# A change to a kernel

A Trainium2 kernel in raw Bass. Each change is traced through the code before it is run; then its result is given, and at the end why.

## The reference

~~~python
import numpy as np
import jax
import jax.numpy as jnp
def _softmax(x, axis=-1):
    return jax.nn.softmax(x, axis=axis)
def _gelu(x):
    return jax.nn.gelu(x, approximate=True)
def _silu(x):
    return jax.nn.silu(x)
def _sigmoid(x):
    return jax.nn.sigmoid(x)
def _layernorm(x, axis=-1, eps=1e-5):
    m = jnp.mean(x, axis=axis, keepdims=True)
    v = jnp.var(x, axis=axis, keepdims=True)
    return (x - m) / jnp.sqrt(v + eps)
def _scatter_add(tgt, idx, src, axis=0):
    return tgt.at[idx].add(src)
def _segment_sum(src, seg, n):
    return jax.ops.segment_sum(src, seg, n)
kernel_name = 'mk_adj_resnorm_d1_adj_64_16c427'
def setup_inputs(seed: int = 0):
    np.random.seed(seed)
    _w = jnp.asarray
    def _rec_inputs():
        import jax
        import jax.numpy as jnp
        _gk = jax.random.key(seed)
        x = -9.806e-05 + 1 * jax.random.normal(jax.random.fold_in(_gk, 1), (8192, 64), jnp.float32)
        _a = jax.random.bernoulli(jax.random.fold_in(_gk, 2), 0.00195312, (8192, 8192))
        _a = jnp.logical_or(_a, jnp.swapaxes(_a, -1, -2))
        _a = jnp.logical_or(_a, jnp.eye(8192, dtype=bool))
        _af = _a.astype(jnp.float32)
        adj = _af
        return x, adj
    x, adj = _rec_inputs()
    def _L0_gnn_setup():
        import jax, jax.numpy as jnp
        import numpy as np
        N, D_IN, D_OUT = (8192, 64, 64)
        MAX_NEIGH = 100
        DECAY = 0.5
        key = jax.random.key(seed)
        k1, k2, k3, k4 = jax.random.split(key, 4)
        stdv = 1.0 / np.sqrt(D_OUT)
        inputs = {'input': jax.random.normal(k1, (N, D_IN), dtype=jnp.float32), 'adj': jax.random.randint(k2, (N, N), 0, 2).astype(jnp.float32), 'weight': jax.random.uniform(k3, (D_IN, D_OUT), minval=-stdv, maxval=stdv, dtype=jnp.float32), 'bias': jax.random.uniform(k4, (D_OUT,), minval=-stdv, maxval=stdv, dtype=jnp.float32)}
        return inputs
    _L0_gnn_all = _L0_gnn_setup()
    _L0_gnn_in = {k: v for k, v in _L0_gnn_all.items() if k in ('weight', 'bias', )}
    del _L0_gnn_all
    return {
        "x": x,
        "adj": adj,
        "L0_gnn_weight": _L0_gnn_in["weight"],
        "L0_gnn_bias": _L0_gnn_in["bias"],
    }
def reference(x, adj, L0_gnn_weight, L0_gnn_bias):
    import jax
    import jax.numpy as jnp
    def _L0_gnn_ref(input, adj, weight, bias):
        import jax, jax.numpy as jnp
        import numpy as np
        N, D_IN, D_OUT = (8192, 64, 64)
        MAX_NEIGH = 100
        DECAY = 0.5
        support = input @ weight
        mask = (adj != 0).astype(support.dtype)
        rank = jnp.cumsum(mask, axis=1)
        deg = rank[:, -1:]
        k = jnp.minimum(deg, float(MAX_NEIGH))
        pos = rank - (deg - k)
        w = mask * jnp.where(pos > 0, DECAY ** (k - pos), 0.0)
        out = w @ support + bias
        return out
    x = _layernorm(x + _L0_gnn_ref(x, adj, L0_gnn_weight, L0_gnn_bias), axis=-1)
    return x
_drawn_inputs = setup_inputs
def setup_inputs(seed=0):
    import zlib
    import numpy as np
    out = dict(_drawn_inputs(seed))
    spreads = {}
    factors = {}
    for name, (base, spread) in spreads.items():
        noise = np.random.default_rng([zlib.crc32(name.encode()), seed]).standard_normal(out[name].shape)
        drawn = base * np.exp(spread * noise) if base else spread * noise
        out[name] = jnp.asarray(drawn.astype(out[name].dtype))
    for name, factor in factors.items():
        out[name] = (out[name] * factor).astype(out[name].dtype)
    return out
~~~

## The kernel

This version passes the check below.

~~~python
def bass_decayed_graph_layernorm(nc, x, adj, weight, bias, out):
    from contextlib import ExitStack
    import concourse.bass as bass
    from concourse import mybir
    fp32, bf16, u16 = mybir.dt.float32, mybir.dt.bfloat16, mybir.dt.uint16
    ALU = mybir.AluOpType
    ACT = mybir.ActivationFunctionType
    P = 128
    N, D = x.shape
    BLOCKS = N // P
    CHAINS = 2
    RUN = 4 * P
    ROWS = CHAINS * RUN
    TILES = ROWS // P
    SLABS = N // ROWS
    GROUP = 4
    RING = 4
    PASS = GROUP * RING
    PASSES = BLOCKS // PASS
    GROUPS = SLABS * BLOCKS // GROUP
    PARTS = 3
    PER_BANK = 2
    BANKS = TILES // PER_BANK
    MAX_NEIGH = 100
    OWN = 128
    SCALE = 2.0 ** (127 - MAX_NEIGH)
    EPS = 1e-5
    NORM_STEPS = 22
    PREP = 8
    PREPS = BLOCKS // PREP
    with ExitStack() as ctx:
        def sb(name, shape, dt):
            return ctx.enter_context(nc.sbuf_tensor(name, shape, dt))
        def pb(name, shape, dt):
            return ctx.enter_context(nc.psum_tensor(name, shape, dt))
        def sem(name):
            return ctx.enter_context(nc.semaphore(name))
        adj_ring = [sb(f"adj_ring{r}", [P, TILES, GROUP * P], fp32) for r in range(RING)]
        x_rows = sb("x_rows", [P, BLOCKS, D], fp32)
        x_bias = sb("x_bias", [P, BLOCKS, D], fp32)
        w_sb = sb("w_sb", [D, D], fp32)
        bias_sb = sb("bias_sb", [P, D], fp32)
        ident_f = sb("ident_f", [P, P], fp32)
        ident_b = sb("ident_b", [P, P], bf16)
        after = sb("after", [P, P], bf16)
        rest = sb("rest", [P, P], bf16)
        zeros = sb("zeros", [P, RUN], bf16)
        x_turned = sb("x_turned", [D, 2, PREP * P], fp32)
        sup_f = sb("sup_f", [P, 2, PREP * D], fp32)
        left_f = sb("left_f", [P, 2, PREP * D], fp32)
        support = sb("support", [P, BLOCKS, PARTS, D], bf16)
        mask = [sb(f"mask{i}", [P, ROWS], bf16) for i in range(4)]
        wts = [[sb(f"wts{c}_{i}", [P, RUN], bf16) for i in range(2)] for c in range(CHAINS)]
        sums = sb("sums", [P, TILES, PARTS, D], fp32)
        weight_bias = sb("weight_bias", [P, 1], fp32)
        y = sb("y", [P, TILES, D], fp32)
        y2 = sb("y2", [P, TILES, D], fp32)
        halves = sb("halves", [P, TILES, D // 2], fp32)
        mean = sb("mean", [P, TILES], fp32)
        inv = sb("inv", [P, TILES], fp32)
        one_dth = sb("one_dth", [P, TILES], fp32)
        eps = sb("eps", [P, TILES], fp32)
        minus_half = sb("minus_half", [P, TILES], fp32)
        result = sb("result", [P, TILES, D], fp32)
        turned = [pb(f"turned{i}", [P, ROWS], bf16) for i in range(2)]
        count = [pb(f"count{c}", [P, RUN], fp32) for c in range(CHAINS)]
        acc = [pb(f"acc{b}", [P, RUN], fp32) for b in range(BANKS)]
        consts_made = sem("consts_made")
        const_steps = sem("const_steps")
        small_loaded = sem("small_loaded")
        x_loaded = sem("x_loaded")
        x_transposed = sem("x_transposed")
        x_copied = sem("x_copied")
        sup_summed = sem("sup_summed")
        sup_copied = sem("sup_copied")
        sup_steps = sem("sup_steps")
        sup_split = sem("sup_split")
        adj_loaded = [sem(f"adj_loaded{r}") for r in range(RING)]
        block_turned = sem("block_turned")
        mask_ready = sem("mask_ready")
        counted = [sem(f"counted{c}") for c in range(CHAINS)]
        wts_ready = [sem(f"wts_ready{c}") for c in range(CHAINS)]
        slab_summed = sem("slab_summed")
        sums_copied = sem("sums_copied")
        norm_steps = sem("norm_steps")
        stored = sem("stored")
        block = ctx.enter_context(nc.Block())
        @block.sync
        def _(sp):
            sp.dma_start(w_sb[:, :], weight).then_inc(small_loaded, 16)
            sp.dma_start(bias_sb[:, :], bias.rearrange("(a d) -> a d", a=1).broadcast_to([P, D]))\
              .then_inc(small_loaded, 16)
            sp.dma_start(x_rows[:, :, :], x.rearrange("(t p) d -> p t d", p=P)).then_inc(x_loaded, 16)
            adj_tiles = adj.rearrange("(s t p) c -> s p t c", p=P, t=TILES)
            def load(r, slab, first_col):
                return sp.dma_start(adj_ring[r][:, :, :],
                             adj_tiles[bass.ds(slab, 1), :, :, bass.ds(first_col, GROUP * P)]
                             .rearrange("s p t c -> (s p) t c")).then_inc(adj_loaded[r], 16)
            def load_pass(slab, q):
                turned_before = sp.snap((slab * PASSES + q) * PASS - PASS)
                last_col = sp.snap(N - q * (PASS * P))
                for r in range(RING):
                    last_turned = sp.to_reg(turned_before + (r + 1) * GROUP)
                    load(r, slab, last_col - (r + 1) * (GROUP * P)).wait_op(
                        block_turned, last_turned, "sem-ge")
            for r in range(RING):
                load(r, 0, N - (r + 1) * (GROUP * P))
            with sp.Fori(1, PASSES) as q:
                load_pass(0, q)
            with sp.Fori(1, SLABS) as slab:
                with sp.Fori(0, PASSES) as q:
                    load_pass(slab, q)
        @block.gpsimd
        def _(pool):
            pool.memset(ident_f[:, :], 0.0).then_inc(const_steps, 1)
            pool.memset(after[:, :], 0.0).then_inc(const_steps, 1)
            pool.memset(rest[:, :], -1.0).then_inc(const_steps, 1)
            pool.memset(zeros[:, :], 0.0).then_inc(const_steps, 1)
            pool.memset(minus_half[:, :], -0.5).then_inc(const_steps, 1)
            pool.memset(one_dth[:, :], 1.0 / D).then_inc(const_steps, 1)
            pool.memset(eps[:, :], EPS).then_inc(const_steps, 1)
            pool.wait_ge(const_steps, 7)
            pool.affine_select(out=ident_f[:, :], in_=ident_f[:, :], compare_op=ALU.not_equal, fill=1.0,
                               base=0, pattern=[[-1, P]], channel_multiplier=1).then_inc(const_steps, 1)
            pool.affine_select(out=after[:, :], in_=after[:, :], compare_op=ALU.is_ge, fill=-1.0,
                               base=0, pattern=[[1, P]], channel_multiplier=-1).then_inc(const_steps, 1)
            pool.affine_select(out=rest[:, :], in_=rest[:, :], compare_op=ALU.is_ge, fill=0.0,
                               base=0, pattern=[[1, P]], channel_multiplier=-1).then_inc(const_steps, 1)
            pool.wait_ge(const_steps, 10)
            pool.affine_select(out=after[:, :], in_=after[:, :], compare_op=ALU.not_equal,
                               fill=float(OWN), base=0, pattern=[[-1, P]], channel_multiplier=1)\
                .then_inc(const_steps, 1)
            pool.affine_select(out=rest[:, :], in_=rest[:, :], compare_op=ALU.not_equal,
                               fill=-1.0 - OWN, base=0, pattern=[[-1, P]], channel_multiplier=1)\
                .then_inc(const_steps, 1)
            pool.tensor_copy(ident_b[:, :], ident_f[:, :]).then_inc(const_steps, 1)
            pool.wait_ge(const_steps, 13)
            pool.memset(y[:, :, :], 0.0).then_inc(consts_made, 1)
            pool.wait_ge(small_loaded, 32)
            pool.wait_ge(x_loaded, 16)
            pool.tensor_tensor(x_bias[:, :, :], x_rows[:, :, :],
                               bias_sb[:, :].rearrange("p (a d) -> p a d", a=1).broadcast_to([P, BLOCKS, D]),
                               ALU.add).then_inc(norm_steps, 1)
            out_tiles = out.rearrange("(s t p) d -> s p t d", p=P, t=TILES)
            def spread(a):
                return a.rearrange("p (t a) -> p t a", a=1).broadcast_to([P, TILES, D])
            def add_halves(total, values, step):
                half = D // 2
                while half > 1:
                    step(pool.tensor_tensor(halves[:, :, 0:half], values[:, :, 0:half],
                                            values[:, :, half:2 * half], ALU.add))
                    values, half = halves, half // 2
                step(pool.tensor_tensor(total[:, :].rearrange("p (t a) -> p t a", a=1), values[:, :, 0:1],
                                        values[:, :, 1:2], ALU.add))
            def norm(slab):
                before = pool.snap(slab * NORM_STEPS + 1)
                steps = [0]
                def step(instruction):
                    instruction.then_inc(norm_steps, 1)
                    steps[0] += 1
                    pool.wait_ge(norm_steps, before + steps[0])
                pool.wait_ge(norm_steps, before)
                pool.wait_ge(sums_copied, (slab + 1) * BANKS)
                step(pool.tensor_tensor(y[:, :, :], sums[:, :, 2, :], sums[:, :, 1, :], ALU.add))
                step(pool.tensor_tensor(y[:, :, :], y[:, :, :], sums[:, :, 0, :], ALU.add))
                step(pool.tensor_tensor(y[:, :, :], y[:, :, :], x_bias[:, bass.ds(slab * TILES, TILES), :],
                                        ALU.add))
                add_halves(mean, y, step)
                step(pool.tensor_tensor(mean[:, :], mean[:, :], one_dth[:, :], ALU.mult))
                step(pool.tensor_tensor(y[:, :, :], y[:, :, :], spread(mean[:, :]), ALU.subtract))
                step(pool.tensor_tensor(y2[:, :, :], y[:, :, :], y[:, :, :], ALU.mult))
                add_halves(inv, y2, step)
                step(pool.tensor_tensor(inv[:, :], inv[:, :], one_dth[:, :], ALU.mult))
                step(pool.tensor_tensor(inv[:, :], inv[:, :], eps[:, :], ALU.add))
                step(pool.tensor_tensor(inv[:, :], inv[:, :], minus_half[:, :], ALU.pow))
                step(pool.tensor_tensor(result[:, :, :], y[:, :, :], spread(inv[:, :]), ALU.mult))
                assert steps[0] == NORM_STEPS
                pool.dma_start(out_tiles[bass.ds(slab, 1), :, :, :].rearrange("s p t d -> (s p) t d"),
                               result[:, :, :]).then_inc(stored, 16)
                pool.wait_ge(stored, (slab + 1) * 16)
            with pool.Fori(0, SLABS) as slab:
                norm(slab)
        @block.scalar
        def _(act):
            for s in range(PREPS):
                for h in range(2):
                    act.wait_ge(x_transposed, 2 * s + h + 1)
                    if h == 0 and s >= 2:
                        act.wait_ge(sup_summed, s - 1)
                    act.activation(x_turned[:, s % 2, h * RUN:(h + 1) * RUN], acc[h][0:D, :], ACT.Copy)\
                       .then_inc(x_copied, 1)
                act.wait_ge(sup_summed, s + 1)
                if s >= 2:
                    act.wait_ge(sup_split, s - 1)
                act.activation(sup_f[:, s % 2, :], acc[2 + s % 2][:, :], ACT.Copy, scale=SCALE)\
                   .then_inc(sup_copied, 1)
                act.activation(support[:, s * PREP:(s + 1) * PREP, 0, :],
                               acc[2 + s % 2][:, :].rearrange("p (t d) -> p t d", d=D), ACT.Copy, scale=SCALE)\
                   .then_inc(sup_copied, 1)
            def weigh(c, k, done):
                act.wait_ge(counted[c], done + (k + 1))
                act.activation(wts[c][k % 2][:, :].bitcast(u16), count[c][:, :], ACT.Relu,
                               scale=128.0, bias=weight_bias[:, 0:1]).then_inc(wts_ready[c], 1)
            with act.Fori(0, SLABS) as slab:
                with act.Fori(0, PASSES) as q:
                    done = act.snap((slab * PASSES + q) * PASS)
                    for k in range(PASS):
                        for c in range(CHAINS):
                            weigh(c, k, done)
                act.wait_ge(slab_summed, slab + 1)
                act.wait_ge(norm_steps, slab * NORM_STEPS + 1)
                for b in range(BANKS):
                    act.activation(sums[:, b * PER_BANK:(b + 1) * PER_BANK, :, :],
                                   acc[b][:, 0:PER_BANK * PARTS * D]
                                   .rearrange("p (t s d) -> p t s d", t=PER_BANK, s=PARTS),
                                   ACT.Copy).then_inc(sums_copied, 1)
        @block.vector
        def _(dve):
            dve.memset(weight_bias[:, :], 128.0 * (MAX_NEIGH - OWN)).then_inc(consts_made, 1)
            for s in range(PREPS):
                tiles = support[:, s * PREP:(s + 1) * PREP, :, :]
                f = sup_f[:, s % 2, :].rearrange("p (t d) -> p t d", d=D)
                left = left_f[:, s % 2, :].rearrange("p (t d) -> p t d", d=D)
                dve.wait_ge(sup_copied, 2 * s + 2)
                dve.tensor_tensor(left, f, tiles[:, :, 0, :], ALU.subtract).then_inc(sup_steps, 1)
                dve.wait_ge(sup_steps, 2 * s + 1)
                dve.tensor_copy(tiles[:, :, 1, :], left).then_inc(sup_steps, 1)
                dve.wait_ge(sup_steps, 2 * s + 2)
                dve.tensor_tensor(tiles[:, :, 2, :], left, tiles[:, :, 1, :], ALU.subtract)\
                   .then_inc(sup_split, 1)
            with dve.Fori(0, SLABS * PASSES) as step:
                done = dve.snap(step * PASS)
                for k in range(PASS):
                    dve.wait_ge(block_turned, done + (k + 1))
                    dve.tensor_scalar(mask[k % 4][:, :], turned[k % 2][:, :], 0.0, None, ALU.not_equal)\
                       .then_inc(mask_ready, 1)
        @block.tensor
        def _(pe):
            mm = nc.tensor.matmul
            pe.wait_ge(consts_made, 2)
            pe.wait_ge(small_loaded, 32)
            pe.wait_ge(x_loaded, 16)
            def turn_x(s):
                for h in range(2):
                    if s >= 1:
                        pe.wait_ge(x_copied, 2 * s - 1 + h)
                    for t in range(PREP // 2):
                        last = nc.tensor.transpose(acc[h][0:D, t * P:(t + 1) * P],
                                                   x_rows[:, s * PREP + h * (PREP // 2) + t, :],
                                                   ident_f[:, :])
                    last.then_inc(x_transposed, 1)
            turn_x(0)
            for s in range(PREPS):
                if s + 1 < PREPS:
                    turn_x(s + 1)
                pe.wait_ge(x_copied, 2 * s + 2)
                if s >= 2:
                    pe.wait_ge(sup_copied, 2 * s - 2)
                for t in range(PREP):
                    last = mm(acc[2 + s % 2][:, t * D:(t + 1) * D], x_turned[:, s % 2, t * P:(t + 1) * P],
                              w_sb[:, :], start=True, stop=True)
                last.then_inc(sup_summed, 1)
            def turn(k, loads, first):
                r, b = k // GROUP % RING, k % GROUP
                if first == 0 and b == 0:
                    pe.wait_ge(adj_loaded[r], loads)
                upper = adj_ring[r][:, :, :].bitcast(bf16)
                col = (GROUP - 1 - b) * 2 * P
                for t in range(first, first + TILES // 2):
                    last = nc.tensor.transpose(turned[k % 2][:, t * P:(t + 1) * P],
                                               upper[:, t, col + 1:col + 2 * P:2], ident_b[:, :])
                if first:
                    last.then_inc(block_turned, 1)
            def count_after(c, k, done):
                if c == 0:
                    pe.wait_ge(mask_ready, done + (k + 1))
                mm(count[c][:, :], after[:, :], mask[k % 4][:, c * RUN:(c + 1) * RUN], start=False,
                   stop=True, skip_group_check=True).then_inc(counted[c], 1)
            def count_rest_and_add_up(c, k, done, blk):
                pe.wait_ge(wts_ready[c], done + (k + 1))
                mm(count[c][:, :], rest[:, :], mask[k % 4][:, c * RUN:(c + 1) * RUN], start=False,
                   stop=True, skip_group_check=True)
                for t in range(RUN // P):
                    tile = c * (RUN // P) + t
                    at = tile % PER_BANK * PARTS * D
                    last = mm(acc[tile // PER_BANK][:, at:at + PARTS * D], wts[c][k % 2][:, t * P:(t + 1) * P],
                              support[:, bass.ds(blk, 1), :, :].rearrange("p b s d -> p (b s d)"),
                              start=False, stop=True, skip_group_check=True)
                return last
            def start_slab(slab):
                for c in range(CHAINS):
                    last = mm(count[c][:, :], zeros[:, 0:P], zeros[:, :], start=True, stop=True,
                              skip_group_check=True)
                if slab is not None:
                    last.then_inc(slab_summed, 1)
                    pe.wait_ge(sums_copied, slab * BANKS)
                else:
                    pe.wait_ge(sup_copied, 2 * PREPS)
                for b in range(BANKS):
                    mm(acc[b][:, :], zeros[:, 0:P], zeros[:, :], start=True, stop=True, skip_group_check=True)
            def one_pass(slab, q, final=False):
                n = pe.snap(slab * PASSES + q)
                done = pe.snap(n * PASS)
                loads = pe.snap((n + 1) * 16)
                first_blk = pe.snap((BLOCKS - 1) - q * PASS)
                def ahead(k, first):
                    if k < PASS:
                        turn(k, loads, first)
                    elif not final:
                        turn(k - PASS, loads + 16, first)
                count_after(0, 0, done)
                for k in range(PASS):
                    blk = pe.snap(first_blk - k)
                    ahead(k + 2, 0)
                    count_after(1, k, done)
                    count_rest_and_add_up(0, k, done, blk)
                    ahead(k + 2, TILES // 2)
                    if k + 1 < PASS:
                        count_after(0, k + 1, done)
                    last = count_rest_and_add_up(1, k, done, blk)
                return last
            for k in range(2):
                for first in (0, TILES // 2):
                    turn(k, 16, first)
            pe.wait_ge(sup_split, PREPS)
            start_slab(None)
            with pe.Fori(0, SLABS - 1) as slab:
                with pe.Fori(0, PASSES) as q:
                    one_pass(slab, q)
                start_slab(slab + 1)
            with pe.Fori(0, PASSES - 1) as q:
                one_pass(SLABS - 1, q)
            one_pass(SLABS - 1, PASSES - 1, final=True).then_inc(slab_summed, 1)
def kernel(**inputs):
    import concourse.bacc as bacc
    import numpy as np
    from concourse import mybir
    from concourse.bass_utils import run_bass_kernel_spmd
    nc = bacc.Bacc("TRN2", target_bir_lowering=False, num_devices=1)
    arrays, args = {}, []
    for name in ("x", "adj", "L0_gnn_weight", "L0_gnn_bias"):
        a = np.ascontiguousarray(inputs[name])
        arrays[f"in_{name}"] = a
        args.append(nc.dram_tensor(f"in_{name}", a.shape, mybir.dt.from_np(a.dtype), kind="ExternalInput").ap())
    args.append(nc.dram_tensor("out_0", inputs["x"].shape, mybir.dt.float32, kind="ExternalOutput").ap())
    bass_decayed_graph_layernorm(nc, *args)
    return run_bass_kernel_spmd(nc, [arrays], core_ids=[0]).results[0]["out_0"]
~~~

## The check

Each version is built for the chip and then run in the instruction-level simulator with its race detector on. The run must end, and the outputs must be finite and agree with the reference within bounds. A version can fail by a data race, a semaphore race, a deadlock, NaN or inf, wrong values, a read of memory that it has not written, or a refusal by the build. The simulator fills memory that was never written with NaN and refuses most reads of bytes that still belong to an earlier tile.

## Change 1, to the kernel above

~~~diff
--- before.py
+++ after.py
@@ -1,23 +1,23 @@
-def bass_decayed_graph_layernorm(nc, x, adj, weight, bias, out):
+def bass_decayed_graph_layernorm(nc, x, x_columns, adj_blocks, weight, bias, out):
     from contextlib import ExitStack
     import concourse.bass as bass
     from concourse import mybir
     fp32, bf16, u16 = mybir.dt.float32, mybir.dt.bfloat16, mybir.dt.uint16
     ALU = mybir.AluOpType
     ACT = mybir.ActivationFunctionType
+    AX = mybir.AxisListType
     P = 128
     N, D = x.shape
     BLOCKS = N // P
+    SLABS, GROUPS, _, GROUP, ROWS = adj_blocks.shape
     CHAINS = 2
-    RUN = 4 * P
-    ROWS = CHAINS * RUN
+    RUN = ROWS // CHAINS
     TILES = ROWS // P
-    SLABS = N // ROWS
-    GROUP = 4
+    RUN_TILES = RUN // P
     RING = 4
     PASS = GROUP * RING
     PASSES = BLOCKS // PASS
-    GROUPS = SLABS * BLOCKS // GROUP
+    MASKS = 8
     PARTS = 3
     PER_BANK = 2
     BANKS = TILES // PER_BANK
@@ -25,9 +25,9 @@
     OWN = 128
     SCALE = 2.0 ** (127 - MAX_NEIGH)
     EPS = 1e-5
-    NORM_STEPS = 22
-    PREP = 8
+    PREP = RUN // D
     PREPS = BLOCKS // PREP
+    NORM_STEPS = 10
     with ExitStack() as ctx:
         def sb(name, shape, dt):
             return ctx.enter_context(nc.sbuf_tensor(name, shape, dt))
@@ -35,76 +35,73 @@
             return ctx.enter_context(nc.psum_tensor(name, shape, dt))
         def sem(name):
             return ctx.enter_context(nc.semaphore(name))
-        adj_ring = [sb(f"adj_ring{r}", [P, TILES, GROUP * P], fp32) for r in range(RING)]
-        x_rows = sb("x_rows", [P, BLOCKS, D], fp32)
-        x_bias = sb("x_bias", [P, BLOCKS, D], fp32)
+        adj_ring = [sb(f"adj_ring{r}", [P, GROUP, ROWS], fp32) for r in range(RING)]
+        mask = [sb(f"mask{i}", [P, ROWS], bf16) for i in range(MASKS)]
+        wts = [[sb(f"wts{c}_{i}", [P, RUN], bf16) for i in range(2)] for c in range(CHAINS)]
+        x_cols = sb("x_cols", [D, N], fp32)
         w_sb = sb("w_sb", [D, D], fp32)
-        bias_sb = sb("bias_sb", [P, D], fp32)
-        ident_f = sb("ident_f", [P, P], fp32)
-        ident_b = sb("ident_b", [P, P], bf16)
+        sup_f = sb("sup_f", [P, 2, PREP * D], fp32)
+        left_f = sb("left_f", [P, 2, PREP * D], fp32)
+        support = sb("support", [P, BLOCKS, PARTS, D], bf16)
         after = sb("after", [P, P], bf16)
         rest = sb("rest", [P, P], bf16)
         zeros = sb("zeros", [P, RUN], bf16)
-        x_turned = sb("x_turned", [D, 2, PREP * P], fp32)
-        sup_f = sb("sup_f", [P, 2, PREP * D], fp32)
-        left_f = sb("left_f", [P, 2, PREP * D], fp32)
-        support = sb("support", [P, BLOCKS, PARTS, D], bf16)
-        mask = [sb(f"mask{i}", [P, ROWS], bf16) for i in range(4)]
-        wts = [[sb(f"wts{c}_{i}", [P, RUN], bf16) for i in range(2)] for c in range(CHAINS)]
+        ones = sb("ones", [P, RUN], bf16)
+        seed = sb("seed", [P, P], bf16)
+        x_bias = sb("x_bias", [P, BLOCKS, D], fp32)
+        bias_sb = sb("bias_sb", [P, D], fp32)
         sums = sb("sums", [P, TILES, PARTS, D], fp32)
-        weight_bias = sb("weight_bias", [P, 1], fp32)
         y = sb("y", [P, TILES, D], fp32)
         y2 = sb("y2", [P, TILES, D], fp32)
-        halves = sb("halves", [P, TILES, D // 2], fp32)
         mean = sb("mean", [P, TILES], fp32)
+        var = sb("var", [P, TILES], fp32)
         inv = sb("inv", [P, TILES], fp32)
-        one_dth = sb("one_dth", [P, TILES], fp32)
-        eps = sb("eps", [P, TILES], fp32)
         minus_half = sb("minus_half", [P, TILES], fp32)
         result = sb("result", [P, TILES, D], fp32)
-        turned = [pb(f"turned{i}", [P, ROWS], bf16) for i in range(2)]
         count = [pb(f"count{c}", [P, RUN], fp32) for c in range(CHAINS)]
         acc = [pb(f"acc{b}", [P, RUN], fp32) for b in range(BANKS)]
-        consts_made = sem("consts_made")
-        const_steps = sem("const_steps")
-        small_loaded = sem("small_loaded")
+        spare = [pb(f"spare{b}", [P, RUN], fp32) for b in range(2)]
+        prep_bank = spare + count + acc
+        ones_made = sem("ones_made")
+        tri_steps = sem("tri_steps")
+        tri_made = sem("tri_made")
+        w_loaded = sem("w_loaded")
+        cols_loaded = sem("cols_loaded")
+        bias_loaded = sem("bias_loaded")
         x_loaded = sem("x_loaded")
-        x_transposed = sem("x_transposed")
-        x_copied = sem("x_copied")
         sup_summed = sem("sup_summed")
         sup_copied = sem("sup_copied")
         sup_steps = sem("sup_steps")
         sup_split = sem("sup_split")
         adj_loaded = [sem(f"adj_loaded{r}") for r in range(RING)]
-        block_turned = sem("block_turned")
         mask_ready = sem("mask_ready")
+        mask_used = sem("mask_used")
         counted = [sem(f"counted{c}") for c in range(CHAINS)]
         wts_ready = [sem(f"wts_ready{c}") for c in range(CHAINS)]
         slab_summed = sem("slab_summed")
         sums_copied = sem("sums_copied")
         norm_steps = sem("norm_steps")
+        inverted = sem("inverted")
         stored = sem("stored")
         block = ctx.enter_context(nc.Block())
         @block.sync
         def _(sp):
-            sp.dma_start(w_sb[:, :], weight).then_inc(small_loaded, 16)
+            sp.dma_start(w_sb[:, :], weight).then_inc(w_loaded, 16)
+            sp.dma_start(x_cols[:, :], x_columns).then_inc(cols_loaded, 16)
+            def load(r, slab, group):
+                return sp.dma_start(adj_ring[r][:, :, :],
+                                    adj_blocks[bass.ds(slab, 1), bass.ds(group, 1), :, :, :]
+                                    .rearrange("s g p b r -> (s g p) b r")).then_inc(adj_loaded[r], 16)
+            def load_pass(slab, q):
+                before = sp.snap((slab * PASSES + q) * PASS - PASS)
+                for r in range(RING):
+                    compared = sp.to_reg(before + (r + 1) * GROUP)
+                    load(r, slab, q * RING + r).wait_op(mask_ready, compared, "sem-ge")
+            for r in range(RING):
+                load(r, 0, r)
             sp.dma_start(bias_sb[:, :], bias.rearrange("(a d) -> a d", a=1).broadcast_to([P, D]))\
-              .then_inc(small_loaded, 16)
-            sp.dma_start(x_rows[:, :, :], x.rearrange("(t p) d -> p t d", p=P)).then_inc(x_loaded, 16)
-            adj_tiles = adj.rearrange("(s t p) c -> s p t c", p=P, t=TILES)
-            def load(r, slab, first_col):
-                return sp.dma_start(adj_ring[r][:, :, :],
-                             adj_tiles[bass.ds(slab, 1), :, :, bass.ds(first_col, GROUP * P)]
-                             .rearrange("s p t c -> (s p) t c")).then_inc(adj_loaded[r], 16)
-            def load_pass(slab, q):
-                turned_before = sp.snap((slab * PASSES + q) * PASS - PASS)
-                last_col = sp.snap(N - q * (PASS * P))
-                for r in range(RING):
-                    last_turned = sp.to_reg(turned_before + (r + 1) * GROUP)
-                    load(r, slab, last_col - (r + 1) * (GROUP * P)).wait_op(
-                        block_turned, last_turned, "sem-ge")
-            for r in range(RING):
-                load(r, 0, N - (r + 1) * (GROUP * P))
+              .then_inc(bias_loaded, 16)
+            sp.dma_start(x_bias[:, :, :], x.rearrange("(t p) d -> p t d", p=P)).then_inc(x_loaded, 16)
             with sp.Fori(1, PASSES) as q:
                 load_pass(0, q)
             with sp.Fori(1, SLABS) as slab:
@@ -112,101 +109,59 @@
                     load_pass(slab, q)
         @block.gpsimd
         def _(pool):
-            pool.memset(ident_f[:, :], 0.0).then_inc(const_steps, 1)
-            pool.memset(after[:, :], 0.0).then_inc(const_steps, 1)
-            pool.memset(rest[:, :], -1.0).then_inc(const_steps, 1)
-            pool.memset(zeros[:, :], 0.0).then_inc(const_steps, 1)
-            pool.memset(minus_half[:, :], -0.5).then_inc(const_steps, 1)
-            pool.memset(one_dth[:, :], 1.0 / D).then_inc(const_steps, 1)
-            pool.memset(eps[:, :], EPS).then_inc(const_steps, 1)
-            pool.wait_ge(const_steps, 7)
-            pool.affine_select(out=ident_f[:, :], in_=ident_f[:, :], compare_op=ALU.not_equal, fill=1.0,
-                               base=0, pattern=[[-1, P]], channel_multiplier=1).then_inc(const_steps, 1)
+            pool.memset(zeros[:, :], 0.0).then_inc(ones_made, 1)
+            pool.memset(ones[:, :], 1.0).then_inc(ones_made, 1)
+            pool.memset(seed[:, :], (MAX_NEIGH - OWN) / P).then_inc(ones_made, 1)
+            pool.memset(after[:, :], 0.0).then_inc(tri_steps, 1)
+            pool.memset(rest[:, :], -1.0).then_inc(tri_steps, 1)
+            pool.wait_ge(tri_steps, 2)
             pool.affine_select(out=after[:, :], in_=after[:, :], compare_op=ALU.is_ge, fill=-1.0,
-                               base=0, pattern=[[1, P]], channel_multiplier=-1).then_inc(const_steps, 1)
+                               base=0, pattern=[[1, P]], channel_multiplier=-1).then_inc(tri_steps, 1)
             pool.affine_select(out=rest[:, :], in_=rest[:, :], compare_op=ALU.is_ge, fill=0.0,
-                               base=0, pattern=[[1, P]], channel_multiplier=-1).then_inc(const_steps, 1)
-            pool.wait_ge(const_steps, 10)
+                               base=0, pattern=[[1, P]], channel_multiplier=-1).then_inc(tri_steps, 1)
+            pool.wait_ge(tri_steps, 4)
             pool.affine_select(out=after[:, :], in_=after[:, :], compare_op=ALU.not_equal,
                                fill=float(OWN), base=0, pattern=[[-1, P]], channel_multiplier=1)\
-                .then_inc(const_steps, 1)
+                .then_inc(tri_made, 1)
             pool.affine_select(out=rest[:, :], in_=rest[:, :], compare_op=ALU.not_equal,
                                fill=-1.0 - OWN, base=0, pattern=[[-1, P]], channel_multiplier=1)\
-                .then_inc(const_steps, 1)
-            pool.tensor_copy(ident_b[:, :], ident_f[:, :]).then_inc(const_steps, 1)
-            pool.wait_ge(const_steps, 13)
-            pool.memset(y[:, :, :], 0.0).then_inc(consts_made, 1)
-            pool.wait_ge(small_loaded, 32)
+                .then_inc(tri_made, 1)
+            pool.memset(minus_half[:, :], -0.5).then_inc(tri_steps, 1)
+            pool.wait_ge(tri_steps, 5)
+            pool.wait_ge(bias_loaded, 16)
             pool.wait_ge(x_loaded, 16)
-            pool.tensor_tensor(x_bias[:, :, :], x_rows[:, :, :],
+            pool.tensor_tensor(x_bias[:, :, :], x_bias[:, :, :],
                                bias_sb[:, :].rearrange("p (a d) -> p a d", a=1).broadcast_to([P, BLOCKS, D]),
                                ALU.add).then_inc(norm_steps, 1)
             out_tiles = out.rearrange("(s t p) d -> s p t d", p=P, t=TILES)
-            def spread(a):
-                return a.rearrange("p (t a) -> p t a", a=1).broadcast_to([P, TILES, D])
-            def add_halves(total, values, step):
-                half = D // 2
-                while half > 1:
-                    step(pool.tensor_tensor(halves[:, :, 0:half], values[:, :, 0:half],
-                                            values[:, :, half:2 * half], ALU.add))
-                    values, half = halves, half // 2
-                step(pool.tensor_tensor(total[:, :].rearrange("p (t a) -> p t a", a=1), values[:, :, 0:1],
-                                        values[:, :, 1:2], ALU.add))
-            def norm(slab):
+            with pool.Fori(0, SLABS) as slab:
                 before = pool.snap(slab * NORM_STEPS + 1)
-                steps = [0]
-                def step(instruction):
-                    instruction.then_inc(norm_steps, 1)
-                    steps[0] += 1
-                    pool.wait_ge(norm_steps, before + steps[0])
-                pool.wait_ge(norm_steps, before)
-                pool.wait_ge(sums_copied, (slab + 1) * BANKS)
-                step(pool.tensor_tensor(y[:, :, :], sums[:, :, 2, :], sums[:, :, 1, :], ALU.add))
-                step(pool.tensor_tensor(y[:, :, :], y[:, :, :], sums[:, :, 0, :], ALU.add))
-                step(pool.tensor_tensor(y[:, :, :], y[:, :, :], x_bias[:, bass.ds(slab * TILES, TILES), :],
-                                        ALU.add))
-                add_halves(mean, y, step)
-                step(pool.tensor_tensor(mean[:, :], mean[:, :], one_dth[:, :], ALU.mult))
-                step(pool.tensor_tensor(y[:, :, :], y[:, :, :], spread(mean[:, :]), ALU.subtract))
-                step(pool.tensor_tensor(y2[:, :, :], y[:, :, :], y[:, :, :], ALU.mult))
-                add_halves(inv, y2, step)
-                step(pool.tensor_tensor(inv[:, :], inv[:, :], one_dth[:, :], ALU.mult))
-                step(pool.tensor_tensor(inv[:, :], inv[:, :], eps[:, :], ALU.add))
-                step(pool.tensor_tensor(inv[:, :], inv[:, :], minus_half[:, :], ALU.pow))
-                step(pool.tensor_tensor(result[:, :, :], y[:, :, :], spread(inv[:, :]), ALU.mult))
-                assert steps[0] == NORM_STEPS
+                pool.wait_ge(norm_steps, before + (NORM_STEPS - 1))
+                pool.tensor_tensor(inv[:, :], var[:, :], minus_half[:, :], ALU.pow).then_inc(inverted, 1)
+                pool.wait_ge(norm_steps, before + NORM_STEPS)
                 pool.dma_start(out_tiles[bass.ds(slab, 1), :, :, :].rearrange("s p t d -> (s p) t d"),
                                result[:, :, :]).then_inc(stored, 16)
-                pool.wait_ge(stored, (slab + 1) * 16)
-            with pool.Fori(0, SLABS) as slab:
-                norm(slab)
+            pool.wait_ge(stored, 16 * SLABS)
         @block.scalar
         def _(act):
             for s in range(PREPS):
-                for h in range(2):
-                    act.wait_ge(x_transposed, 2 * s + h + 1)
-                    if h == 0 and s >= 2:
-                        act.wait_ge(sup_summed, s - 1)
-                    act.activation(x_turned[:, s % 2, h * RUN:(h + 1) * RUN], acc[h][0:D, :], ACT.Copy)\
-                       .then_inc(x_copied, 1)
                 act.wait_ge(sup_summed, s + 1)
                 if s >= 2:
                     act.wait_ge(sup_split, s - 1)
-                act.activation(sup_f[:, s % 2, :], acc[2 + s % 2][:, :], ACT.Copy, scale=SCALE)\
+                act.activation(sup_f[:, s % 2, :], prep_bank[s][:, :], ACT.Copy, scale=SCALE)\
                    .then_inc(sup_copied, 1)
-                act.activation(support[:, s * PREP:(s + 1) * PREP, 0, :],
-                               acc[2 + s % 2][:, :].rearrange("p (t d) -> p t d", d=D), ACT.Copy, scale=SCALE)\
+                first = BLOCKS - (s + 1) * PREP
+                act.activation(support[:, first:first + PREP, 0, :],
+                               prep_bank[s][:, :].rearrange("p (t d) -> p t d", d=D), ACT.Copy, scale=SCALE)\
                    .then_inc(sup_copied, 1)
-            def weigh(c, k, done):
-                act.wait_ge(counted[c], done + (k + 1))
-                act.activation(wts[c][k % 2][:, :].bitcast(u16), count[c][:, :], ACT.Relu,
-                               scale=128.0, bias=weight_bias[:, 0:1]).then_inc(wts_ready[c], 1)
             with act.Fori(0, SLABS) as slab:
                 with act.Fori(0, PASSES) as q:
                     done = act.snap((slab * PASSES + q) * PASS)
                     for k in range(PASS):
                         for c in range(CHAINS):
-                            weigh(c, k, done)
+                            act.wait_ge(counted[c], done + (k + 1))
+                            act.activation(wts[c][k % 2][:, :].bitcast(u16), count[c][:, :], ACT.Relu,
+                                           scale=128.0).then_inc(wts_ready[c], 1)
                 act.wait_ge(slab_summed, slab + 1)
                 act.wait_ge(norm_steps, slab * NORM_STEPS + 1)
                 for b in range(BANKS):
@@ -216,9 +171,9 @@
                                    ACT.Copy).then_inc(sums_copied, 1)
         @block.vector
         def _(dve):
-            dve.memset(weight_bias[:, :], 128.0 * (MAX_NEIGH - OWN)).then_inc(consts_made, 1)
-            for s in range(PREPS):
-                tiles = support[:, s * PREP:(s + 1) * PREP, :, :]
+            def split(s):
+                first = BLOCKS - (s + 1) * PREP
+                tiles = support[:, first:first + PREP, :, :]
                 f = sup_f[:, s % 2, :].rearrange("p (t d) -> p t d", d=D)
                 left = left_f[:, s % 2, :].rearrange("p (t d) -> p t d", d=D)
                 dve.wait_ge(sup_copied, 2 * s + 2)
@@ -228,120 +183,154 @@
                 dve.wait_ge(sup_steps, 2 * s + 2)
                 dve.tensor_tensor(tiles[:, :, 2, :], left, tiles[:, :, 1, :], ALU.subtract)\
                    .then_inc(sup_split, 1)
-            with dve.Fori(0, SLABS * PASSES) as step:
-                done = dve.snap(step * PASS)
+            def compare(k):
+                dve.tensor_scalar(mask[k % MASKS][:, :], adj_ring[k // GROUP][:, k % GROUP, :], 0.0, None,
+                                  ALU.not_equal).then_inc(mask_ready, 1)
+            def compare_pass(slab, q):
+                n = dve.snap(slab * PASSES + q)
+                used_before = dve.snap(n * PASS - MASKS)
                 for k in range(PASS):
-                    dve.wait_ge(block_turned, done + (k + 1))
-                    dve.tensor_scalar(mask[k % 4][:, :], turned[k % 2][:, :], 0.0, None, ALU.not_equal)\
-                       .then_inc(mask_ready, 1)
+                    if k % GROUP == 0:
+                        dve.wait_ge(adj_loaded[k // GROUP], (n + 1) * 16)
+                    dve.wait_ge(mask_used, used_before + (k + 1))
+                    compare(k)
+            def norm(slab):
+                before = dve.snap(slab * NORM_STEPS + 1)
+                steps = [0]
+                def step(instruction):
+                    instruction.then_inc(norm_steps, 1)
+                    steps[0] += 1
+                    if steps[0] < NORM_STEPS:
+                        dve.wait_ge(norm_steps, before + steps[0])
+                def spread(a):
+                    return a[:, :].rearrange("p (t a) -> p t a", a=1).broadcast_to([P, TILES, D])
+                tt = dve.tensor_tensor
+                dve.wait_ge(norm_steps, before)
+                dve.wait_ge(sums_copied, (slab + 1) * BANKS)
+                step(tt(y[:, :, :], sums[:, :, 2, :], sums[:, :, 1, :], ALU.add))
+                step(tt(y[:, :, :], y[:, :, :], sums[:, :, 0, :], ALU.add))
+                step(tt(y[:, :, :], y[:, :, :], x_bias[:, bass.ds(slab * TILES, TILES), :], ALU.add))
+                step(dve.tensor_reduce(mean[:, :], y[:, :, :], AX.X, ALU.add))
+                step(dve.tensor_scalar(mean[:, :], mean[:, :], 1.0 / D, None, ALU.mult))
+                step(tt(y[:, :, :], y[:, :, :], spread(mean), ALU.subtract))
+                step(tt(y2[:, :, :], y[:, :, :], y[:, :, :], ALU.mult))
+                step(dve.tensor_reduce(var[:, :], y2[:, :, :], AX.X, ALU.add))
+                step(dve.tensor_scalar(var[:, :], var[:, :], 1.0 / D, EPS, ALU.mult, ALU.add))
+                dve.wait_ge(inverted, slab + 1)
+                if not isinstance(slab, int) or slab > 0:
+                    dve.wait_ge(stored, slab * 16)
+                step(tt(result[:, :, :], y[:, :, :], spread(inv), ALU.mult))
+                assert steps[0] == NORM_STEPS
+            for k in range(PASS):
+                if k % GROUP == 0:
+                    dve.wait_ge(adj_loaded[k // GROUP], 16)
+                if k >= MASKS:
+                    dve.wait_ge(mask_used, k - MASKS + 1)
+                compare(k)
+                if k < PREPS:
+                    split(k)
+            with dve.Fori(1, PASSES) as q:
+                compare_pass(0, q)
+            compare_pass(1, 0)
+            norm(0)
+            with dve.Fori(1, PASSES) as q:
+                compare_pass(1, q)
+            with dve.Fori(2, SLABS) as slab:
+                compare_pass(slab, 0)
+                norm(slab - 1)
+                with dve.Fori(1, PASSES) as q:
+                    compare_pass(slab, q)
+            norm(SLABS - 1)
         @block.tensor
         def _(pe):
             mm = nc.tensor.matmul
-            pe.wait_ge(consts_made, 2)
-            pe.wait_ge(small_loaded, 32)
-            pe.wait_ge(x_loaded, 16)
-            def turn_x(s):
-                for h in range(2):
-                    if s >= 1:
-                        pe.wait_ge(x_copied, 2 * s - 1 + h)
-                    for t in range(PREP // 2):
-                        last = nc.tensor.transpose(acc[h][0:D, t * P:(t + 1) * P],
-                                                   x_rows[:, s * PREP + h * (PREP // 2) + t, :],
-                                                   ident_f[:, :])
-                    last.then_inc(x_transposed, 1)
-            turn_x(0)
+            pe.wait_ge(w_loaded, 16)
+            pe.wait_ge(cols_loaded, 16)
             for s in range(PREPS):
-                if s + 1 < PREPS:
-                    turn_x(s + 1)
-                pe.wait_ge(x_copied, 2 * s + 2)
-                if s >= 2:
-                    pe.wait_ge(sup_copied, 2 * s - 2)
                 for t in range(PREP):
-                    last = mm(acc[2 + s % 2][:, t * D:(t + 1) * D], x_turned[:, s % 2, t * P:(t + 1) * P],
+                    tile = BLOCKS - (s + 1) * PREP + t
+                    last = mm(prep_bank[s][:, t * D:(t + 1) * D], x_cols[:, tile * P:(tile + 1) * P],
                               w_sb[:, :], start=True, stop=True)
                 last.then_inc(sup_summed, 1)
-            def turn(k, loads, first):
-                r, b = k // GROUP % RING, k % GROUP
-                if first == 0 and b == 0:
-                    pe.wait_ge(adj_loaded[r], loads)
-                upper = adj_ring[r][:, :, :].bitcast(bf16)
-                col = (GROUP - 1 - b) * 2 * P
-                for t in range(first, first + TILES // 2):
-                    last = nc.tensor.transpose(turned[k % 2][:, t * P:(t + 1) * P],
-                                               upper[:, t, col + 1:col + 2 * P:2], ident_b[:, :])
-                if first:
-                    last.then_inc(block_turned, 1)
-            def count_after(c, k, done):
-                if c == 0:
-                    pe.wait_ge(mask_ready, done + (k + 1))
-                mm(count[c][:, :], after[:, :], mask[k % 4][:, c * RUN:(c + 1) * RUN], start=False,
-                   stop=True, skip_group_check=True).then_inc(counted[c], 1)
-            def count_rest_and_add_up(c, k, done, blk):
-                pe.wait_ge(wts_ready[c], done + (k + 1))
-                mm(count[c][:, :], rest[:, :], mask[k % 4][:, c * RUN:(c + 1) * RUN], start=False,
-                   stop=True, skip_group_check=True)
-                for t in range(RUN // P):
-                    tile = c * (RUN // P) + t
-                    at = tile % PER_BANK * PARTS * D
-                    last = mm(acc[tile // PER_BANK][:, at:at + PARTS * D], wts[c][k % 2][:, t * P:(t + 1) * P],
-                              support[:, bass.ds(blk, 1), :, :].rearrange("p b s d -> p (b s d)"),
-                              start=False, stop=True, skip_group_check=True)
-                return last
+            pe.wait_ge(ones_made, 3)
+            pe.wait_ge(tri_made, 2)
             def start_slab(slab):
                 for c in range(CHAINS):
-                    last = mm(count[c][:, :], zeros[:, 0:P], zeros[:, :], start=True, stop=True,
+                    last = mm(count[c][:, :], seed[:, :], ones[:, :], start=True, stop=True,
                               skip_group_check=True)
-                if slab is not None:
+                if isinstance(slab, int):
+                    pe.wait_ge(sup_copied, 2 * PREPS)
+                else:
                     last.then_inc(slab_summed, 1)
                     pe.wait_ge(sums_copied, slab * BANKS)
-                else:
-                    pe.wait_ge(sup_copied, 2 * PREPS)
                 for b in range(BANKS):
                     mm(acc[b][:, :], zeros[:, 0:P], zeros[:, :], start=True, stop=True, skip_group_check=True)
-            def one_pass(slab, q, final=False):
-                n = pe.snap(slab * PASSES + q)
-                done = pe.snap(n * PASS)
-                loads = pe.snap((n + 1) * 16)
+            def one_pass(slab, q, first=False):
+                done = pe.snap((slab * PASSES + q) * PASS)
                 first_blk = pe.snap((BLOCKS - 1) - q * PASS)
-                def ahead(k, first):
-                    if k < PASS:
-                        turn(k, loads, first)
-                    elif not final:
-                        turn(k - PASS, loads + 16, first)
-                count_after(0, 0, done)
+                def count_after(c, k):
+                    if c == 0:
+                        pe.wait_ge(mask_ready, done + (k + 1))
+                    mm(count[c][:, :], after[:, :], mask[k % MASKS][:, c * RUN:(c + 1) * RUN],
+                       start=False, stop=True, skip_group_check=True).then_inc(counted[c], 1)
+                def count_rest_and_add_up(c, k, blk):
+                    pe.wait_ge(wts_ready[c], done + (k + 1))
+                    last = mm(count[c][:, :], rest[:, :], mask[k % MASKS][:, c * RUN:(c + 1) * RUN],
+                              start=False, stop=True, skip_group_check=True)
+                    if c == CHAINS - 1:
+                        last.then_inc(mask_used, 1)
+                    if first and c == 0 and k % PREP == 0:
+                        pe.wait_ge(sup_split, k // PREP + 1)
+                    for t in range(RUN_TILES):
+                        tile = c * RUN_TILES + t
+                        at = tile % PER_BANK * PARTS * D
+                        last = mm(acc[tile // PER_BANK][:, at:at + PARTS * D],
+                                  wts[c][k % 2][:, t * P:(t + 1) * P],
+                                  support[:, bass.ds(blk, 1), :, :].rearrange("p b s d -> p (b s d)"),
+                                  start=False, stop=True, skip_group_check=True)
+                    return last
+                count_after(0, 0)
                 for k in range(PASS):
                     blk = pe.snap(first_blk - k)
-                    ahead(k + 2, 0)
-                    count_after(1, k, done)
-                    count_rest_and_add_up(0, k, done, blk)
-                    ahead(k + 2, TILES // 2)
+                    count_after(1, k)
+                    count_rest_and_add_up(0, k, blk)
                     if k + 1 < PASS:
-                        count_after(0, k + 1, done)
-                    last = count_rest_and_add_up(1, k, done, blk)
+                        count_after(0, k + 1)
+                    last = count_rest_and_add_up(1, k, blk)
                 return last
-            for k in range(2):
-                for first in (0, TILES // 2):
-                    turn(k, 16, first)
+            start_slab(0)
+            one_pass(0, 0, first=True)
             pe.wait_ge(sup_split, PREPS)
-            start_slab(None)
-            with pe.Fori(0, SLABS - 1) as slab:
+            with pe.Fori(1, PASSES) as q:
+                one_pass(0, q)
+            with pe.Fori(1, SLABS) as slab:
+                start_slab(slab)
                 with pe.Fori(0, PASSES) as q:
                     one_pass(slab, q)
-                start_slab(slab + 1)
-            with pe.Fori(0, PASSES - 1) as q:
-                one_pass(SLABS - 1, q)
-            one_pass(SLABS - 1, PASSES - 1, final=True).then_inc(slab_summed, 1)
+            mm(spare[0][:, 0:P], zeros[:, 0:P], zeros[:, 0:P], start=True, stop=True)\
+                .then_inc(slab_summed, 1)
 def kernel(**inputs):
     import concourse.bacc as bacc
     import numpy as np
     from concourse import mybir
     from concourse.bass_utils import run_bass_kernel_spmd
+    P, GROUP, ROWS = 128, 4, 1024
+    x, adj = np.asarray(inputs["x"]), np.asarray(inputs["adj"])
+    n = x.shape[0]
+    adj_blocks = adj.T.reshape(n // (P * GROUP), GROUP, P, n // ROWS, ROWS)[::-1, ::-1].transpose(3, 0, 2, 1, 4)
+    laid_out = {
+        "x": x,
+        "x_columns": x.T,
+        "adj_blocks": adj_blocks,
+        "weight": np.asarray(inputs["L0_gnn_weight"]),
+        "bias": np.asarray(inputs["L0_gnn_bias"]),
+    }
     nc = bacc.Bacc("TRN2", target_bir_lowering=False, num_devices=1)
     arrays, args = {}, []
-    for name in ("x", "adj", "L0_gnn_weight", "L0_gnn_bias"):
-        a = np.ascontiguousarray(inputs[name])
+    for name, a in laid_out.items():
+        a = np.ascontiguousarray(a)
         arrays[f"in_{name}"] = a
         args.append(nc.dram_tensor(f"in_{name}", a.shape, mybir.dt.from_np(a.dtype), kind="ExternalInput").ap())
-    args.append(nc.dram_tensor("out_0", inputs["x"].shape, mybir.dt.float32, kind="ExternalOutput").ap())
+    args.append(nc.dram_tensor("out_0", x.shape, mybir.dt.float32, kind="ExternalOutput").ap())
     bass_decayed_graph_layernorm(nc, *args)
     return run_bass_kernel_spmd(nc, [arrays], core_ids=[0]).results[0]["out_0"]
~~~

### Trace

1. Hunks in order.
- Signature and constants: `x_columns` and `adj_blocks` arrive from the host. `RUN`=512, `TILES`=8, `PREP`=512/64=8, `PREPS`=8, `MASKS`=8, `NORM_STEPS`=10.
- Buffers: the ring is now [P, GROUP, ROWS]. There are 8 masks, `x_cols`, `ones` and `seed`. `turned` is removed and two `spare` banks are added, with `prep_bank = spare + count + acc`.
- Semaphores: `mask_used`, `inverted`, `tri_*`, `ones_made` and separate load semaphores come in. `block_turned` and the `x_*` transposition semaphores go.
- sync: column-block loads, paced by `mask_ready`.
- gpsimd: constants, `x_bias` in place, `inv` by pow, the store.
- scalar: evacuates `prep_bank[s]`; the Relu loses its bias operand.
- vector: compares straight from the ring, splits support, performs the norm.
- tensor: prep into eight banks, seeded `start_slab`, `mask_used` increments, a last `spare[0]` matmul.
- host: lays out transposed and reversed adjacency blocks.

2. Space. The ring takes 4 x 4 x 1024 x 4 = 65536 B, masks 16384, wts 4096, x_cols 32768, sup_f and left_f 8192, support 24576, x_bias 16384, sums 6144, y/y2/result 6144, and the rest about 3.5 KB. That is about 180 KiB, under the roughly 208 KiB usable. PSUM holds 2 + 4 + 2 = 8 banks, exactly full.

3. Layout. `adj.T` is reshaped to (16, 4, 128, 8, 1024), both block axes are reversed, and the transpose gives [slab, group, p, b, row]. Group 0, b 0 therefore holds columns of block 63. On PE, `first_blk - k` for q=0, k=0 is 63, so they agree. For k=15 it is 48, matching group 3, b 3. At q=3, k=15 it is 63-48-15=0, also consistent.

4. Does the seed replace the bias correctly? Before, the Relu input was 128*count + 128*(100-128). Now each count cell begins at 128 * (-28/128) = -28, and scale 128 gives the same number. -0.21875 is exact in bf16. The `start=True` matmul covers all 512 columns and 128 partitions, so later `start=False` matmuls add to it.

5. Mask ring. First pass: k=8 waits `mask_used >= 1`, and that increment sits on the chain-1 `rest` matmul of k=0, the last PE reader of mask 0. In a later pass n=1, `used_before`=8, so k=0 waits 9, meaning block 8, which used slot 0. This is the right owner. The ring reload for n=1, r=0 waits `mask_ready >= 4`, after the four compares of that slot.

6. Prep on PE: for s in 0..7, eight matmuls go to `prep_bank[s]`: s=0,1 spare, s=2 `count[0]`, s=3 `count[1]`, s=4..7 `acc[0..3]`. Each bank is written once during prep, so no reuse wait is needed inside this loop. Evacuation on ACT is:
`act.wait_ge(sup_summed, s + 1)`, then for s>=2 `act.wait_ge(sup_split, s - 1)`, then two reads of `prep_bank[s][:, :]`, incrementing `sup_copied`.
ACT therefore reads `count[0]` at s=2, only after `sup_split >= 1`, and `count[1]` at s=3, only after `sup_split >= 2`.

7. What does PE do next to those banks? After prep it runs `pe.wait_ge(ones_made, 3)` and `pe.wait_ge(tri_made, 2)`, then `start_slab(0)`. Its first statements are
`last = mm(count[c][:, :], seed[:, :], ones[:, :], start=True, ...)` for c=0,1, and only afterwards comes `pe.wait_ge(sup_copied, 2 * PREPS)`.
Is there any earlier wait on ACT? The PE stream before these matmuls waits on `w_loaded`, `cols_loaded`, `ones_made` and `tri_made`. The first two come from sync DMAs and the last two from gpsimd memsets and selects. None of those depends on ACT having read a prep bank.

8. Is an order given the other way? ACT's s=2 read needs `sup_summed >= 3`, which only puts it after PE's third prep group. It does not put PE's seed matmul after the read. The wait that would do so, `sup_copied` at 16, guards only the `acc` zeroing below it. In the old code `count` was not a prep bank, so that position was harmless; with `prep_bank` it is not.

9. Schedule by hand. ACT at s=2 needs `sup_split` 1, which DVE gives after `adj_loaded[0]` reaches 16 (a 2 MiB load), `compare(0)` and three split ops. PE needs only the small constants and its own prep. PE will likely write -28 into `count[0]` before ACT reads s=2, so support blocks 40..47 and 32..39 would also be spoiled. On a schedule where the two overlap in time, it is a collision of a TensorE write and a ScalarE read in one bank; the Trainium skill (PSUM) states that this pairing raises an error and that readers get wrong data. Either way nothing orders the pair.

10. Deadlock? ACT s=7 needs `sup_split >= 6`, that is split(5), which follows compare(5), below `MASKS`, so it needs no `mask_used`. PE's wait for `sup_copied` 16 is then met. In pass 0, k=0 waits `sup_split` 1 (blocks 56..63) and k=8 waits 2 (blocks 48..55), which are the blocks read. No cycle appears.

11. Norm. DVE step 9 writes `var`, gpsimd waits `before + 9`, writes `inv` and raises `inverted`; DVE waits on it and then on `stored` at slab*16 before rewriting `result`. The store waits `before + 10`. ACT's next write of `sums` waits `slab * 10 + 1`, after the whole earlier norm. `x_bias` is added in place before `norm_steps` reaches 1.

12. `slab_summed`: seven `start_slab(1..7)` increments plus the final spare matmul make 8, as ACT's last slab needs. `spare[0]` was read by ACT before `sup_copied` reached 16, so that reuse is ordered. Operand forms are legal: VectorE reads SBUF, ScalarE reads PSUM, and gpsimd stays off PSUM.

13. Weighing. The fault in steps 7 and 8 is present on every schedule: the seed matmul into `count[0]` and `count[1]` is unordered with ACT's reads of the prep results there. Wrong values would follow, but the race detector should object first, at start-up. The forecast is a data race on the count banks.

Verdict before the run: it fails with a data race (chance of passing: 3 in 100).

### Result

The version failed with a data race.

~~~text
PsumBankConflict: PSUM bank conflict (core 0): PE WRITE(count0) and the earlier Activation READ(count0) both use PSUM bank 0, partitions 0-31, and nothing orders them: the earlier instruction is Activation instruction #6 and engine PE is only synchronized with Activation instructions through #0.
Prior Instruction I-224 : ACT Activation out=[dt.bfloat16@support_set+7680:[[12288, 128], [192, 8], [1, 64]]] in=[dt.float32@count0_set:[[512, 128], [1, 512]], 0, 134217728, 0] func=ActivationFunctionType.Copy  update:S[sup_copied]++1
Current Instruction I-981 :  PE Matmult wait:S[tri_made]>=2 out=[dt.float32@count0_set:[[512, 128], [1, 512]]] in=[dt.bfloat16@ones_set:[[512, 128], [1, 512]], dt.bfloat16@seed_set:[[128, 128], [1, 128]]] start_tensor_calc=True stop_tensor_calc=True tile_size=(128, 128) tile_position=(0, 0) 
~~~

## Why change 1 failed

Another version passed the same check. Against the failing version:

~~~diff
--- before.py
+++ after.py
@@ -255,12 +255,12 @@
             pe.wait_ge(ones_made, 3)
             pe.wait_ge(tri_made, 2)
             def start_slab(slab):
+                if isinstance(slab, int):
+                    pe.wait_ge(sup_copied, 2 * PREPS)
                 for c in range(CHAINS):
                     last = mm(count[c][:, :], seed[:, :], ones[:, :], start=True, stop=True,
                               skip_group_check=True)
-                if isinstance(slab, int):
-                    pe.wait_ge(sup_copied, 2 * PREPS)
-                else:
+                if not isinstance(slab, int):
                     last.then_inc(slab_summed, 1)
                     pe.wait_ge(sums_copied, slab * BANKS)
                 for b in range(BANKS):
~~~

The change adds `count` to the prep banks with `prep_bank = spare + count + acc`, so ScalarE reads `count[0]` at s=2 and `count[1]` at s=3. On PE, `start_slab(0)` issues the seeding `mm(count[c][:, :], seed[:, :], ones[:, :], start=True, ...)` before `pe.wait_ge(sup_copied, 2 * PREPS)`. The waits above it cover only the loads, `ones_made` and `tri_made`, none of which depends on ScalarE.

The message names this pair. I-224 writes `support` at element 7680 = 40 × 192, so it is the second copy of s=2, Activation instruction #6. I-981 is the seed matmul. PE is synchronized with Activation only through #0, so nothing orders the write after the read.

The rule in the message is that two engines on one bank and quadrant must be ordered; the PSUM page says the same.

In the passing kernel prep used only `acc`, and `pe.wait_ge(sup_split, PREPS)` preceded `start_slab(None)`.

The repair puts the `sup_copied` wait of 16 above the seeds. All sixteen copies have then finished reading, so it is a cure. On a chip the results could be harmed, depending on the timing: a seed that lands first replaces the support sums with -28, and an overlap is a bank collision whose reader mostly gets wrong data, by the PSUM page (not run).

The trace in hindsight. Steps 6 to 8 decided it: they name the buffer, the two engines and the misplaced wait that the message and the repair confirm.

Step 9 is false for this run: "PE will likely write -28 into `count[0]` before ACT reads s=2". The message gives the Activation read as the earlier instruction and the PE write as the current one; the missing order is the fault either way.

The message names `count0` only; the same race on `count[1]` at s=3 is likely, and the repair's wait covers both. The pass settles, for the simulator, the open questions of steps 3 to 5 and 10 to 12: block layout, seed, mask ring, no deadlock, norm hand-offs and the final `spare[0]` matmul.

To carry over. When a change lends a PSUM bank to a preparation phase, check that the wait for the last evacuating read stands before the first matmul that starts the bank's main use, not merely before a later write to other banks.
